# A change to a kernel

A Trainium2 kernel in raw Bass. Each change is traced through the code before it is run; then its result is given, and at the end why.

## The inputs

From the reference program:

~~~python
kernel_name = 'mk_pixart_seq_d1_seqx_r2_87c654'
~~~

The reference program's inputs, by name, type and shape:

~~~text
x: float32 [16, 224, 512]
cond_1024: float32 [16, 512]
ctx_1024: float32 [16, 750, 512]
L0_xcond_W_mod: float32 [512, 3072]
L0_xcond_b_mod: float32 [3072]
L0_xcond_W_qkv: float32 [512, 1536]
L0_xcond_b_qkv: float32 [1536]
L0_xcond_W_proj: float32 [512, 512]
L0_xcond_b_proj: float32 [512]
L0_xcond_W_qc: float32 [512, 512]
L0_xcond_b_qc: float32 [512]
L0_xcond_W_kvc: float32 [512, 1024]
L0_xcond_b_kvc: float32 [1024]
L0_xcond_W_cproj: float32 [512, 512]
L0_xcond_b_cproj: float32 [512]
L0_xcond_W_mlp1: float32 [512, 2048]
L0_xcond_b_mlp1: float32 [2048]
L0_xcond_W_mlp2: float32 [2048, 512]
L0_xcond_b_mlp2: float32 [512]
~~~

## The kernel

This version passes the check below. Parts that the changes do not touch are left out, as marked.

~~~python
from contextlib import ExitStack
import concourse.bass as bass
from concourse import mybir
ALU = mybir.AluOpType
ACT = mybir.ActivationFunctionType
F32 = mybir.dt.float32
F32R = mybir.dt.float32r
AX_X = mybir.AxisListType.X
P = 128
B, N, H = 16, 224, 512
S = 750
NH, HD = 16, 32
MLP = 4 * H
KC = H // P
HPG = P // HD
QT, QN = 2, N // 2
ST, SN = 6, S // 6
SHALF = (4 * SN, 2 * SN)
TERMS = 3
# ... lines 20 to 25 left out
class Batch:
    def __init__(self, c, i=0):
        self.c, self.i = c, i
        self.par = c % 2
    def plus(self, d):
        return Batch(self.c + d, self.i)
    def index(self):
        return self.i * 2 + self.c
    def n(self, per, k):
        return self.i * (2 * per) + (self.c * per + k)
    def pair(self, per, k=0):
        return self.i * per + ((self.c // 2) * per + k)
def wait(eng, sem, value):
    if not (isinstance(value, int) and value <= 0):
        eng.wait_ge(sem, value)
# ... lines 41 to 47 left out
def alloc(nc, ctx, phase):
# ... lines 49 to 53 left out
    def sem(name):
        sems.append(nc.alloc_semaphore(f"{phase}_{name}"))
        return sems[-1]
# ... lines 57 to 61 left out
class Room:
    def __init__(self, nc, phase, at, end):
        self.nc, self.phase, self.at, self.end = nc, phase, at, end
    def take(self, name, shape, dt=F32):
        words = 1
        for n in shape[1:]:
            words *= n
        at, self.at = self.at, self.at + (4 * words + 31) // 32 * 32
        assert self.at <= self.end
        return self.nc.alloc_sbuf_tensor_at(f"{self.phase}_{name}", list(shape), dt, offset=at)
class Seam:
    def __init__(self, sem, bkv):
        self.bkv, self.bkv_in = bkv, sem("bkv_in")
# ... lines 75 to 80 stand in the diff
               context, w_kvc, b_kvc_t, wqkv, wqkv_raw, wkv, wkv_raw, c_in, seam, ident, neg_half, eps):
    with ExitStack() as ctx:
        sb, ps, sem = alloc(nc, ctx, "self")
        wproj = [sb(f"wproj_{s}", [P, KC, H], F32R) for s in "hl"]
        wqc_at = nc.sbuf_base
        wqc = [sb(f"wqc_{s}", [P, KC, H], F32R) for s in "hl"]
# ... lines 87 to 91 left out
        x_at = nc.sbuf_base
        x_in = sb("x_in", [QN, QT, H])
        cond, cond_e, cond_d, cond_i, silu = (sb(name, [P, KC, B]) for name in ("cond", "cond_e", "cond_d", "cond_i", "silu"))
        ROWS = TERMS * HD + 2
        xv = sb("xv", [P, KC, N])
        xT = [sb(f"xT_{s}", [P, KC, N], F32R) for s in "hl"]
        late_at = nc.sbuf_base
        x_res = sb("x_res", [QN, QT, H])
        y = sb("y", [QN, QT, H])
        gate = sb("gate", [QN, H])
# ... lines 102 to 107 stand in the diff
        bm_gates = [nc.alloc_sbuf_tensor_at(f"self_bm_gates{n}", [B, H], F32, offset=oT_at + 4 * N * (1, KC + 1)[n]) for n in range(2)]
        wm_mlp = nc.alloc_sbuf_tensor_at("self_wm_mlp", [P, 2, KC, H], F32, offset=wqc_at)
        bm_t = sb("bm_t", [P, 2 * KC, B])
        nat = [sb(f"nat_{s}", [P, KC, N], F32R) for s in "hl"]
        natq = [sb(f"natq_{s}", [P, KC, N], F32R) for s in "hl"]
        kst_at = nc.sbuf_base
        kst = sb("kst", [ROWS, 2, HPG, KC, N], F32R)
        qst_at = nc.sbuf_base
        qst = sb("qst", [ROWS, 2, KC, HPG, N], F32R)
        wm = nc.alloc_sbuf_tensor_at("self_wm", [P, 2, KC, H], F32, offset=qst_at)
# ... lines 118 to 123 stand in the diff
        seam.vt = nc.alloc_sbuf_tensor_at("cross_vt0", [SN, ST, H], F32, offset=qst_at)
        vt = sb("vt", [QN, 2, QT, H])
        ones = sb("ones", [QN, HD])
        ou = sb("ou", [P, N])
        nmax = sb("nmax", [QN, 2, HPG, QT])
        mrow = [sb(f"mrow_{s}", [HPG * QT, QN], F32R) for s in "hl"]
        rb = sb("rb", [P, N])
        bqs, bqcs = sb("bqs", [P, KC]), sb("bqcs", [P, KC])
        st1, st2 = sb("st1", [QN, QT, 6]), sb("st2", [QN, QT, 6])
        turn = sb("turn", [1, 1])
        mv1, mv2 = sb("mv1", [QN, QT, 2]), sb("mv2", [QN, QT, 2])
# ... lines 135 to 149 left out
        k_ps, k_h, k_l = sem("k_ps"), sem("k_h"), sem("k_l")
# ... lines 151 to 153 left out
        k_stacked = [sem(f"k_stacked{p}") for p in range(2)]
        q_stacked = [sem(f"q_stacked{p}") for p in range(2)]
        first_q = [sem(f"first_q{j}") for j in range(HPG)]
        scored, maxed, m_h, m_ps, m_row, m_in = (sem(s) for s in ("scored", "maxed", "m_h", "m_ps", "m_row", "m_in"))
# ... lines 158 to 170 stand in the diff
        wm_in, w_in = [sem(f"wm_in{i}") for i in range(2, 6)], [sem(f"w_in{i}") for i in range(5 * KC)]
# ... lines 172 to 176 left out
        MOD = (SHIFT_A, SCALE_A, GATE_A, GATE_M, SHIFT_M, SCALE_M)
        mod_raw = [w[:, i] for w in (wm, wm_gates, wm_mlp) for i in range(2)]
        MOD_BANK = (sc_ps[0], sc_ps[1], or_ps, pj_ps[1], pj_ps[0], pj_ps[1])
        FIRST_TX = (tx_ps, or_ps)
# ... lines 181 to 185 left out
        STACK = 16 * HPG * TERMS
        LAG = 6
        block = ctx.enter_context(nc.Block())
        FILL = [[("c", 1, 1), ("k", 0, 0)], [("k", 0, 1)], [("k", 1, 0)], [("k", 1, 1)],
# ... lines 190 to 197 stand in the diff
        def exists(b, f):
# ... lines 199 to 201 left out
        def bank_free(b, kind, c):
# ... lines 203 to 206 left out
            if not before:
                return k_l, 0
# ... lines 209 to 233 left out
        def late(b, h, att, prv):
# ... lines 235 to 247 left out
        def _(sp):
# ... lines 249 to 260 left out
            def place_maxima(b, g):
                sp.wait_ge(m_row, b.n(KC, g + 1))
                for s in range(2):
                    sp.dma_start(qst[TERMS * HD + s:TERMS * HD + s + 1, b.par, g].bitcast(F32), mrow[s][:].bitcast(F32)).then_inc(m_in, 16)
# ... lines 265 to 279 left out
            def load_wkv():
                for k in range(KC):
                    sp.dma_start(wkv_raw[:, k], w_kvc[k * P:(k + 1) * P]).then_inc(wkv_in[k], 16)
            def load_context():
                for half in range(2):
                    sp.dma_start(c_in[:, 3 * half:3 * half + 3],
                                 context[0, 3 * half * SN:(3 * half + 3) * SN].rearrange("(t p) n -> p t n", p=SN)).then_inc(c_loaded[half], 16)
# ... lines 287 to 289 left out
            def load_first_mod(i):
                src = w_mod[:, MOD[i] * H:(MOD[i] + 1) * H].rearrange("(k p) n -> p k n", p=P)
                for half in range(2):
                    at = slice(2 * half, 2 * half + 2)
                    sp.dma_start(mod_raw[i][:, at], src[:, at]).then_inc(first_in[i][half], 16)
            def load_w(kind, src, at):
                for k in range(KC):
                    i = WEIGHTS[kind] + k
                    sp.dma_start(CHUNKS[i][0], src[k * P:(k + 1) * P, at:at + H]).then_inc(w_in[i], 16)
# ... lines 299 to 302 left out
            def body(b, att, nxt, prv, old):
# ... lines 304 to 311 left out
                if att:
                    place_maxima(b, 0)
                if b.c == 0:
                    load_mod(3)
                if nxt:
                    stack(a, k_l, nat, kst, k_stacked, (0, 1, 0))
                if att:
                    place_maxima(b, 1)
                if prv:
# ... lines 321 to 336 stand in the diff
                    store_gates()
# ... lines 338 to 349 left out
            load_x(Batch(1))
            for n, m in enumerate((GATE_A, GATE_M)):
                sp.dma_start(bm_gates[n][:], b_mod[m * H:(m + 1) * H].rearrange("(a n) -> a n", a=1).broadcast_to([B, H])).then_inc(bm_gates_in, 16)
            load_w("p", w_proj, 0)
            sp.dma_start(bproj[:], b_proj.rearrange("(a n) -> a n", a=1).broadcast_to([QN, H])).then_inc(bproj_in, 16)
# ... lines 355 to 362 stand in the diff
                pe.wait_ge(ready, b.n(2, 2))
                for k in range(2):
                    for t in range(QT):
                        at = k * N + t * QN
                        last = pe.transpose(bank[:, at:at + QN], src[:, t, (2 * c + k) * P:(2 * c + k + 1) * P], ident[0:QN, 0:QN])
# ... lines 368 to 371 left out
            def channels(kind, o, c, m, w, first_chunk, src, done, halves=None):
# ... lines 373 to 388 left out
            def score(b, h):
                if h == 0:
                    pe.wait_ge(k_stacked[b.par], b.pair(STACK, STACK))
                if h == 0 and b.c > 0:
                    pe.wait_ge(q_stacked[b.par], q_count(b))
                if h < HPG and b.c == 0:
                    pe.wait_ge(first_q[h], 16 * TERMS)
# ... lines 396 to 521 left out
            def body(b, att, nxt, prv, old):
                for h in range(NH):
# ... lines 524 to 535 left out
                        fill(b, *f)
                    if b.c == B - 1 and h in V_AT:
# ... lines 538 to 544 stand in the diff
                        modulation_rows(h - 9)
                    for o, g in late_group(b, h, att, prv):
                        pv(o, g)
                        sums(o, g)
                    for _, c, _, o in fills(b, h, ("tx",)):
# ... lines 550 to 556 stand in the diff
                    if b.c == 0 and h == NH - 1:
                        pe.wait_ge(v_done, Batch(1).n(2, 2))
# ... lines 559 to 565 left out
            trans(x_in, 0, xhat1, Batch(0), xT_ps, FIRST_TX[0])
# ... lines 567 to 583 left out
        def _(dve):
# ... lines 585 to 597 left out
            def modulate(b, c):
                bank = FIRST_TX[c] if b.c == 0 else tx_ps
# ... lines 600 to 628 left out
            def low_wkv(k):
                dve.wait_ge(wkv_h, k + 1)
                dve.tensor_tensor(wkv[1][:, k], wkv_raw[:, k], wkv[0][:, k].bitcast(F32), ALU.subtract).then_inc(wkv_l, 1)
# ... lines 632 to 650 left out
            def low_k(i):
                g, (c0, cn) = i // 2, KHALVES[i % 2]
                dve.wait_ge(seam.k_h, i + 1)
                dve.scalar_tensor_tensor(out=seam.nat[1][:, g, c0:c0 + cn], in0=k_bank(i)[:, 0:cn], scalar=seam.bkv[:, g:g + 1],
                                         in1=seam.nat[0][:, g, c0:c0 + cn].bitcast(F32), op0=ALU.add, op1=ALU.subtract).then_inc(seam.k_l, 1)
# ... lines 656 to 662 left out
            def split_maxima(b, g):
# ... lines 664 to 666 left out
                dve.tensor_copy(mrow[0][:], turned).then_inc(m_h, 1)
                dve.wait_ge(m_h, b.n(KC, g + 1))
                dve.tensor_tensor(mrow[1][:], turned, mrow[0][:].bitcast(F32), ALU.subtract).then_inc(m_row, 1)
            def normalize(b, g):
                dve.wait_ge(sum_ps, b.n(KC, g + 1))
                wait(dve, o_done, b.n(KC, g))
                dve.reciprocal(rb[:], or_ps[:, R0:R0 + N]).then_inc(inverted, 1)
                dve.wait_ge(pv_done, b.n(KC, g + 1))
                dve.wait_ge(inverted, b.n(KC, g + 1))
                dve.tensor_tensor(ou[:], or_ps[:, 0:N], rb[:], ALU.mult).then_inc(o_done, 1)
# ... lines 677 to 685 left out
            def body(b, att, nxt, prv, old):
                z, y2, far_b = b.plus(-1), b.plus(-2), b.plus(2)
                for h in range(NH):
# ... lines 689 to 694 left out
                    if h == NH - 1 and nxt:
# ... lines 696 to 701 stand in the diff
                        low_y(o, c)
# ... lines 703 to 729 left out
                    if b.c == B - 1 and h == 2:
# ... lines 731 to 738 stand in the diff
                        stats_context(1, 2 * (h - 12))
                        stats_context(1, 2 * (h - 12) + 1)
                    if b.c == B and h == 0:
# ... lines 742 to 750 stand in the diff
                dve.wait_ge(w_h, i + 1)
                dve.scalar_tensor_tensor(out=low, in0=raw, scalar=factor, in1=high.bitcast(F32), op0=ALU.mult,
# ... lines 753 to 787 left out
            dve.memset(kst[TERMS * HD:ROWS, 0].bitcast(F32), 1.0).then_inc(even_ones, 1)
# ... lines 789 to 826 left out
        def _(act):
            def apply_ln(b, t, src, dst, rs, nm, s_nmr, s_out):
                act.wait_ge(s_nmr, b.n(1, 1))
                act.activation(dst[:, t], src[:, t], ACT.Identity, bias=nm[:, t:t + 1], scale=rs[:, t:t + 1]).then_inc(s_out, 1)
            def high_wkv(k):
                act.wait_ge(wkv_in[k], 16)
                act.copy(wkv[0][:, k], wkv_raw[:, k]).then_inc(wkv_h, 1)
# ... lines 834 to 836 left out
            def high_context(o, t):
                act.wait_ge(seam.cT_ps, o * ST + t + 1)
                if o == 0 and t == 0:
                    act.wait_ge(v_ps, 2 * B)
# ... lines 841 to 851 stand in the diff
                    act.wait_ge(turned, NH * (B - 1))
                act.copy(seam.vt[:, t], v_bank(t)[0:SN, 0:H]).then_inc(seam.v_done, 1)
            def high_k(i):
                g, (c0, cn) = i // 2, KHALVES[i % 2]
                act.wait_ge(seam.k_ps, i + 1)
                if i == 0:
                    act.wait_ge(turned, NH * B)
                    act.wait_ge(seam.bkv_in, 16)
                act.activation(seam.nat[0][:, g, c0:c0 + cn], k_bank(i)[:, 0:cn], ACT.Identity, bias=seam.bkv[:, g:g + 1]).then_inc(seam.k_h, 1)
# ... lines 861 to 874 left out
            def exps(b, h):
# ... lines 876 to 879 left out
                act.activation(prT[:, slot(h)], st_ps[h % 2][0:QN, 0:QT * N].rearrange("p (k t) -> p k t", k=QT), ACT.Exp).then_inc(exped, 1)
            def high_o(b, g):
                if g == 0:
                    wait(act, proj_ps, b.n(2, 0))
                act.wait_ge(o_done, b.n(KC, g + 1))
                act.activation(oT[0][:, g], ou[:], ACT.Identity, bias=bqkv[:, 2 * KC + g:2 * KC + g + 1]).then_inc(oT_h, 1)
# ... lines 886 to 889 left out
            def evict(kind, c, part, o):
                if kind == "k" and part == 1:
                    if c == 0 and o.c == 0:
                        act.wait_ge(bias_scaled, 1)
                    if c == 0 and o.c > 0:
                        act.wait_ge(k_stacked[1 - o.par], o.plus(-1).pair(STACK, STACK))
                    highs(o, c, k_ps, k_h, bqkv, KC + 2 * c, nat)
                if kind == "q" and part == 1:
                    for j in range(HPG) if c == 0 and o.c == 1 else ():
                        act.wait_ge(first_q[j], 16 * TERMS)
                    if c == 0 and o.c > 1:
                        act.wait_ge(q_stacked[1 - o.par], q_count(o.plus(-1)))
                        wait(act, qc_out, o.n(32, -96))
                    highs(o, c, q_ps, q_h, bqs, 2 * c, natq)
                if kind == "c" and part == 1:
                    if c == 0:
                        near = min(o.c + 3, B - 1)
                        act.wait_ge(q_stacked[near % 2], q_count(Batch(near)))
                        wait(act, qc_out, o.n(32, 0))
# ... lines 909 to 911 left out
            def body(b, att, nxt, prv, old):
                z, y2 = b.plus(-1), b.plus(-2)
                for h in range(NH):
                    for o, l in late(b, h, att, prv):
# ... lines 916 to 921 stand in the diff
                        high_x(b.plus(2), h - 13)
# ... lines 923 to 928 left out
                    for t in range(QT) if old and h == 1 else ():
                        apply_ln(y2, t, y, x_res, rs2, nm2, nmr2, xhat2)
                    if b.c == 0 and 2 <= h < 2 + KC:
# ... lines 932 to 946 stand in the diff
                        keep_v(LATE_V_AT[h])
# ... lines 948 to 957 stand in the diff
                act.activation(high, raw, ACT.Identity, scale=factor).then_inc(w_h, 1)
            a = Batch(0)
            act.wait_ge(cond_in, 16)
            act.activation(cond_e[:], cond[:], ACT.Exp, scale=-1.0).then_inc(exp_done, 1)
            for t in range(QT):
# ... lines 963 to 979 left out
        def _(pool):
            def rstd(b, mv, ve, rs, s_mv, s_ve, s_rstd):
                pool.wait_ge(s_mv, b.n(1, 1))
                pool.tensor_tensor(ve[:], mv[:, :, 1], eps[0:QN, 0:QT], ALU.add).then_inc(s_ve, 1)
                pool.wait_ge(s_ve, b.n(1, 1))
                pool.tensor_tensor(rs[:], ve[:], neg_half[0:QN, 0:QT], ALU.pow).then_inc(s_rstd, 1)
# ... lines 986 to 990 left out
            def sum_p(b, h):
                g, j = h // HPG, slot(h)
                pool.wait_ge(exped, b.n(NH, h + 1))
                wait(pool, sum_ps, b.n(KC, g if h % HPG else g - 1))
                wait(pool, p_summed, b.n(NH, h))
                pool.tensor_tensor(psum[:, j], prT[:, j, 0], prT[:, j, 1], ALU.add).then_inc(p_summed, 1)
# ... lines 997 to 1014 left out
            def body(b, att, nxt, prv, old):
                a, z, y2, far_b = b.plus(1), b.plus(-1), b.plus(-2), b.plus(2)
                for h in range(NH):
# ... lines 1018 to 1036 left out
                    if h in (12, 13) and prv:
                        after_sums(b, h)
                        residual(z, h - 12)
                        pool.wait_ge(summed, z.n(2, h - 11))
# ... lines 1041 to 1043 left out
            pool.memset(ones[:], 1.0).then_inc(constant, 1)
# ... lines 1045 to 1048 left out
            pool.wait_ge(constant, 1)
            a = Batch(0)
            pool.memset(kst[TERMS * HD:ROWS, 1].bitcast(F32), 1.0).then_inc(odd_ones, 1)
# ... lines 1052 to 1059 left out
def cross_phase(nc, ctx_in_dram, qc, o_dram, wkv, c_in, seam, low_at, pieces, ident, neg_half, eps):
    with ExitStack() as ctx:
        sb, ps, sem = alloc(nc, ctx, "cross")
        ROWS = TERMS * HD + 2
# ... lines 1064 to 1085 stand in the diff
        even_ps = ps("even_ps")
        tr_ps = [ps(f"tr_ps{i}") for i in range(2)]
# ... lines 1088 to 1092 left out
        c_loaded = [sem(f"c_loaded{t}") for t in range(ST)]
        stats_done, mvs, vareps, rstd, nmr, chat = (sem(s) for s in ("stats_done", "mvs", "vareps", "rstd", "nmr", "chat"))
# ... lines 1095 to 1102 stand in the diff
        pv_done, sum_ps, inverted, o_done = (sem(s) for s in ("pv_done", "sum_ps", "inverted", "o_done"))
        o_out = [sem(f"o_out{i}") for i in range(2)]
        STACK, QSTACK = 16 * HPG * TERMS, 16 * TERMS
# ... lines 1106 to 1144 left out
            return latest(b, TURN_BANK[g], sum(len(FILL[h]) for h in range(step)) + len([f for f in FILL[step] if f[0] != "c"]))
        def place(b, fill):
# ... lines 1147 to 1156 stand in the diff
        def bank(h, c):
            return tr_ps[(h + c) % 2]
        def late(b, h, att, prv):
# ... lines 1160 to 1174 left out
        def _(sp):
            def load_c(b, t):
                wait(sp, cT_ps, b.n(ST, t + 1 - ST))
                src = ctx_in_dram[bass.ds(b.index(), 1), t * SN:(t + 1) * SN].rearrange("a p n -> (a p) n")
                sp.dma_start(c_in[:, t], src).then_inc(c_loaded[t], 16)
            def more(b):
# ... lines 1181 to 1186 stand in the diff
            def stack_k(b, g):
                sp.wait_ge(k_l, b.n(2 * KC, 2 * g + 2))
# ... lines 1189 to 1195 stand in the diff
                for s in range(2):
                    sp.dma_start(qst[g][TERMS * HD + s:TERMS * HD + s + 1].bitcast(F32), mrow[s][:].bitcast(F32)).then_inc(m_in, 16)
            def load_pieces(some):
                sp.wait_ge(v_ps, ST * B)
                for g in range(3):
                    sp.wait_ge(k_stacked[g], STACK * B)
                for i in some:
                    sp.dma_start(pieces[i][1], pieces[i][0]).then_inc(w_in[i], 16)
            def body(b, att, nxt, prv):
                a = b.plus(1)
                for g in (2, 3, 0, 1):
                    o = b if g >= 2 else a
                    if (att and not first(b)) if g >= 2 else nxt:
                        load_q(o, g)
                        stack_k(o, g)
                    for t in {0: (), 1: (3, 4), 2: (), 3: ()}[g] if more(b) else ():
                        load_c(b.plus(3), t)
                    if att:
                        place_maxima(b, (g + 2) % KC)
                    if b.c == B - 1:
                        load_pieces({2: range(0, 7), 3: range(7, 14), 0: range(14, len(pieces)), 1: ()}[g])
                    for t in {0: (0, 1, 2), 1: (5,), 2: (), 3: ()}[g] if more(b) else ():
# ... lines 1218 to 1231 stand in the diff
            def fill_(body_b, fill, halves=(0, 1)):
# ... lines 1233 to 1237 left out
                if kind == "c":
                    t, = where
                    wait(pe, chat, here(b).n(ST, t + 1))
                    for k in range(KC):
                        last = pe.transpose(place(body_b, fill)[:, k * SN:(k + 1) * SN], c_in[:, t, k * P:(k + 1) * P], ident[0:SN, 0:SN])
                    last.then_inc(cT_ps, 1)
                if kind == "k":
                    g, half = where
                    if 0 in halves:
                        pe.wait_ge(cT_l, b.n(ST, ST if half else 4))
                    c0, cn = KHALVES[half]
# ... lines 1249 to 1262 left out
            def turn_maxima(b, g):
# ... lines 1264 to 1266 left out
                pe.transpose((even_ps, odd_ps)[TURN_BANK[g]][0:HPG * QT, 0:QN], nmax[:, g % 2], ident[0:QN, 0:QN]).then_inc(m_ps, 1)
            def score(b, h, u):
                g, j = h // HPG, h % HPG
                if j == 0 and u == 0:
                    pe.wait_ge(k_stacked[g], b.n(STACK, STACK))
                    pe.wait_ge(q_stacked[g], b.n(QSTACK, QSTACK))
# ... lines 1273 to 1279 stand in the diff
                if b.c == 0 and h == 0 and c == 0:
                    pe.wait_ge(constant, 2)
                if j == 0 and c == 0:
                    pe.wait_ge(m_in, b.n(32 * KC, 32 * (g + 1)))
# ... lines 1284 to 1290 stand in the diff
                pe.wait_ge(exped, b.n(3 * NH, 3 * HPG * (g + 1)))
# ... lines 1292 to 1294 left out
                for kt in range(ST):
                    for j in range(HPG):
                        h = g * HPG + j
                        last = pe.matmul(or_ps[HD * j:HD * j + HD, 0:N], vt[b.par][:, kt, h * HD:h * HD + HD],
                                         prT[:, slot(h), kt], start=kt == 0, stop=kt == ST - 1)
                last.then_inc(pv_done, 1)
            def sums(b, g):
# ... lines 1302 to 1305 left out
                last.then_inc(sum_ps, 1)
            def whole_sums(g):
# ... lines 1308 to 1311 left out
                last.then_inc(sum_ps, 1)
# ... lines 1313 to 1355 left out
            for u in range(3):
                score(Batch(0), 0, u)
            bodies(pe, body)
# ... lines 1359 to 1365 stand in the diff
                dve.wait_ge(stats_done, here(b).n(ST, 3 * half + 3))
# ... lines 1367 to 1370 left out
            def neg_mean(b, half):
                dve.wait_ge(rstd, here(b).n(2, half + 1))
                at = slice(3 * half, 3 * half + 3)
                dve.scalar_tensor_tensor(out=nm[:, at], in0=mv[:, at, 0], scalar=-1.0, in1=rs[:, at], op0=ALU.mult, op1=ALU.mult).then_inc(nmr, 1)
            def low(b, fill):
# ... lines 1376 to 1383 left out
                if kind == "k":
                    g, half = where
                    c0, cn = KHALVES[half]
                    dve.wait_ge(k_h, b.n(2 * KC, 2 * g + half + 1))
                    dve.scalar_tensor_tensor(out=nat[1][:, g, c0:c0 + cn], in0=place(at_b, fill)[:, 0:cn], scalar=bkv[:, g:g + 1],
                                             in1=nat[0][:, g, c0:c0 + cn].bitcast(F32), op0=ALU.add, op1=ALU.subtract).then_inc(k_l, 1)
# ... lines 1390 to 1455 left out
        def _(act):
# ... lines 1457 to 1460 left out
            def high(b, fill):
                kind, *where = fill
                at_b, b = b, b.plus(OF[kind])
                if kind == "c":
# ... lines 1465 to 1468 left out
                    act.copy(cT[0][:, :, t * SN:(t + 1) * SN], place(at_b, fill)[:, 0:KC * SN].rearrange("p (k n) -> p k n", k=KC)).then_inc(cT_h, 1)
                if kind == "k":
                    g, half = where
                    c0, cn = KHALVES[half]
                    act.wait_ge(k_ps, b.n(2 * KC, 2 * g + half + 1))
                    if half == 0:
                        wait(act, k_stacked[g], b.n(STACK, 0))
                    act.activation(nat[0][:, g, c0:c0 + cn], place(at_b, fill)[:, 0:cn], ACT.Identity, bias=bkv[:, g:g + 1]).then_inc(k_h, 1)
                if kind == "v":
# ... lines 1478 to 1480 left out
                    act.copy(vt[b.par][:, t], place(at_b, fill)[0:SN, 0:H]).then_inc(v_done, 1)
# ... lines 1482 to 1492 left out
            def body(b, att, nxt, prv):
                for h in range(NH):
                    for c in range(ST // 2):
# ... lines 1496 to 1499 left out
                        for o, l in late(b, h, att, prv):
# ... lines 1501 to 1505 left out
                    if due(b, h, 5) is not None:
# ... lines 1507 to 1515 stand in the diff
            def inverse_std(b, half):
                at = slice(3 * half, 3 * half + 3)
                pool.wait_ge(mvs, here(b).n(2, half + 1))
                pool.tensor_tensor(ve[:, at], mv[:, at, 1], eps[0:SN, 0:3], ALU.add).then_inc(vareps, 1)
                pool.wait_ge(vareps, here(b).n(2, half + 1))
                pool.tensor_tensor(rs[:, at], ve[:, at], neg_half[0:SN, 0:3], ALU.pow).then_inc(rstd, 1)
            def store(b, g):
                pool.wait_ge(o_done, b.n(KC, g + 1))
                pool.dma_start(o_dram[g * P:(g + 1) * P, bass.ds(b.index(), 1)].rearrange("p a t -> p (a t)"), ou[:, g % 2]).then_inc(o_out[g % 2], 16)
            def sum_p(b, h):
                g, j = h // HPG, slot(h)
                pool.wait_ge(exped, b.n(3 * NH, 3 * h + 3))
                wait(pool, sum_ps, b.n(KC, g if h % HPG else g - 1))
# ... lines 1529 to 1533 left out
                pool.tensor_tensor(psum[:, j], part[:, 0], part[:, 1], ALU.add).then_inc(p_summed, 1)
            def body(b, att, nxt, prv):
                for h in range(NH):
                    for o, g in late_group(b, h - 3, att, prv):
                        store(o, g)
                    if far(b) and h in (4, 9):
                        inverse_std(b.plus(2), h // 9)
# ... lines 1541 to 1547 stand in the diff
                pool.wait_ge(o_out[i], 32 * B)
def mlp_phase(nc, x1, o_dram, b_vc_t, wcp, b_cproj, w1, b_mlp1_t, w_mlp2, b_mlp2, seam, low_at, gates, out, mod_t, ident, neg_half, eps):
# ... lines 1550 to 1553 left out
    with ExitStack() as ctx:
        sb, ps, sem = alloc(nc, ctx, "mlp")
        rows = lambda v: v.rearrange("(a n) -> a n", a=1).broadcast_to([P, H])
        low = Room(nc, "mlp", low_at, seam.x_at)
        w2 = [low.take("w2_h", [P, MC, H], F32R)]
        o_in = low.take("o_in", [P, KC, P])
        middle = Room(nc, "mlp", seam.x_at + 4 * MLP, seam.kst_at)
# ... lines 1561 to 1574 left out
        top = Room(nc, "mlp", seam.nat_at[1] + 4 * MLP, SBUF_END)
# ... lines 1576 to 1593 left out
        a_done, y_done, gated, summed, out_done = (sem(s) for s in ("a_done", "y_done", "gated", "summed", "out_done"))
# ... lines 1595 to 1619 left out
        FIRST_TURN = (h_ps[0], h_ps[1], c_ps, t_ps)
# ... lines 1621 to 1739 left out
        def _(dve):
# ... lines 1741 to 1777 left out
            def modulate(u):
# ... lines 1779 to 1781 left out
                bank = FIRST_TURN[t] if n == 0 else t_ps
# ... lines 1783 to 1931 left out
def build(nc, x, context, cond_t, w_mod, b_mod, w_qkv, b_qkv_t, w_proj, b_proj, w_qc, b_qc_t, w_kvc, b_kvc_t,
          w_cproj, b_cproj, w_mlp1, b_mlp1_t, w_mlp2, b_mlp2, out):
    x1 = nc.dram_tensor("x1", (B, N, H), F32, kind="Internal").ap()
    qc = nc.dram_tensor("qc", (B, 2, H, N), F32, kind="Internal").ap()
# ... lines 1936 to 1938 left out
        sb, ps, sem = alloc(nc, ctx, "shared")
# ... lines 1940 to 1942 left out
        seam = Seam(sem, sb("bkv", [P, 2 * KC]))
# ... lines 1944 to 1992 left out
~~~

## The check

Each version is built for the chip and then run in the instruction-level simulator with its race detector on. The run must end, and the outputs must be finite and agree with the reference within bounds. A version can fail by a data race, a semaphore race, a deadlock, NaN or inf, wrong values, a read of memory that it has not written, or a refusal by the build. The simulator fills memory that was never written with NaN and refuses most reads of bytes that still belong to an earlier tile.

## Change 1, to the kernel above

~~~diff
--- before.py
+++ after.py
@@ -75,6 +75,16 @@
         self.cT_ps, self.cT_h, self.cT_l = sem("cT_ps"), sem("cT_h"), sem("cT_l")
         self.k_ps, self.k_h, self.k_l = sem("k_ps"), sem("k_h"), sem("k_l")
         self.v_ps, self.v_done = sem("v_ps"), sem("v_done")
+        self.k_stacked, self.q_stacked = sem("k_stacked"), sem("q_stacked")
+        self.c_loaded = [sem(f"c_loaded{half}") for half in range(2)]
+        self.x1_out, self.qc_out = sem("x1_out"), sem("qc_out")
+def stack_first(eng, seam, qc, g, kst, qst, k_done, q_done):
+    for r, s in enumerate((0, 0, 1)):
+        src = qc[0, s, g * P:(g + 1) * P].rearrange("(j d) t -> d j t", d=HD)
+        eng.dma_start(qst[HD * r:HD * r + HD].bitcast(F32), src).then_inc(q_done, 16)
+    for j in range(HPG):
+        for r, s in enumerate((0, 1, 0)):
+            eng.dma_start(kst[j][HD * r:HD * r + HD].bitcast(F32), seam.nat[s][HD * j:HD * j + HD, g].bitcast(F32)).then_inc(k_done, 16)
 SBUF_END = 224 * 1024
 KHALVES = ((0, 376), (376, S - 376))
 def self_phase(nc, x, cond_t, w_mod, b_mod, w_qkv, b_qkv_t, w_proj, b_proj, w_qc, b_qc_t, gates, x1, qc, mod_t,
@@ -102,6 +112,7 @@
         yT = [sb(f"yT_{s}", [P, KC, N], F32R) for s in "hl"]
         oT_at = nc.sbuf_base
         oT = [sb(f"oT_{s}", [P, KC, N], F32R) for s in "hl"]
+        prT_at = nc.sbuf_base
         prT = sb("prT", [QN, HPG + 1, QT, N])
         psum = sb("psum", [QN, HPG + 1, N])
         wm_gates = nc.alloc_sbuf_tensor_at("self_wm_gates", [P, 2, KC, H], F32, offset=late_at)
@@ -118,6 +129,10 @@
         bm = nc.alloc_sbuf_tensor_at("self_bm", [B, 6 * H], F32, offset=qst_at + 8 * KC * H)
         qst_end = nc.sbuf_base
         seam.x_at, seam.kst_at, seam.qst_at, seam.qst_end = x_at, kst_at, qst_at, qst_end
+        seam.free_at = prT_at
+        seam.room = Room(nc, "cross", prT_at, kst_at)
+        seam.kst = seam.room.take("kst0", [TERMS * HD + 2, HPG, S], F32R)
+        seam.qst = seam.room.take("qst0", [TERMS * HD + 2, HPG, N], F32R)
         seam.nat_at = (qst_at - 4 * KC * S, qst_end - 4 * KC * S)
         seam.cT = [nc.alloc_sbuf_tensor_at(f"cross_cT_{s}", [P, KC, S], F32R, offset=at) for s, at in zip("hl", (x_at, kst_at))]
         seam.nat = [nc.alloc_sbuf_tensor_at(f"cross_nat_{s}", [P, KC, S], F32R, offset=at) for s, at in zip("hl", seam.nat_at)]
@@ -158,13 +173,13 @@
         turned, exped, p_summed, constant = (sem(s) for s in ("turned", "exped", "p_summed", "constant"))
         pv_done, sum_ps, inverted, o_done = (sem(s) for s in ("pv_done", "sum_ps", "inverted", "o_done"))
         oT_h, oT_l = sem("oT_h"), sem("oT_l")
-        proj_ps, proj_done, gated, summed, x1_out = (sem(s) for s in ("proj_ps", "proj_done", "gated", "summed", "x1_out"))
+        proj_ps, proj_done, gated, summed = (sem(s) for s in ("proj_ps", "proj_done", "gated", "summed"))
         yT_ps, yT_h, yT_l = sem("yT_ps"), sem("yT_h"), sem("yT_l")
-        qc_out = sem("qc_out")
+        x1_out, qc_out = seam.x1_out, seam.qc_out
         bias_scaled = sem("bias_scaled")
         wkv_in = [sem(f"wkv_in{k}") for k in range(KC)]
         wkv_h, wkv_l = sem("wkv_h"), sem("wkv_l")
-        c_loaded = [sem(f"c_loaded{half}") for half in range(2)]
+        c_loaded = seam.c_loaded
         stats_c, mvs_c, vareps_c, rstd_c, nmr_c, chat_c = (sem(s) for s in ("stats_c", "mvs_c", "vareps_c", "rstd_c", "nmr_c", "chat_c"))
         cond_in, x_first, bm_in, columns_in, bproj_in = (sem(s) for s in ("cond_in", "x_first", "bm_in", "columns_in", "bproj_in"))
         first_in = [[sem(f"first_in{i}{half}") for half in range(2)] for i in range(2)]
@@ -190,8 +205,9 @@
                 [("q", 0, 0), ("ty", 0, 0)], [("q", 0, 1), ("q", 1, 0), ("ty", 1, 0)], [("q", 1, 1)], [("v", 0, 0)],
                 [("v", 0, 1), ("v", 1, 0)], [("v", 1, 1)], [("p", 0, 0)], [("p", 0, 1), ("p", 1, 0)],
                 [("p", 1, 1), ("tx", 0, 0)], [("c", 0, 0), ("tx", 1, 0)], [("c", 0, 1)], [("c", 1, 0)]]
-        TILES_AT, NEXT_TILES_AT = {6: (0, 1), 7: (2, 3), 8: (4, 5)}, {10: (0, 1, 2), 11: (3, 4, 5)}
-        V_AT, LATE_V_AT, K_AT = {9: 0, 10: 1}, {0: 2, 1: 3, 2: 4, 3: 5}, {6: (0, 1), 7: (2, 3), 8: (4, 5), 9: (6, 7)}
+        TILES_AT, V_AT, LATE_V_AT = {6: (0, 1), 7: (2, 3), 8: (4, 5)}, {9: 0, 10: 1}, {0: 2, 1: 3, 2: 4, 3: 5}
+        K_AT = {(0, 7): (0,), (0, 8): (1,), (0, 12): (2, 3), (0, 13): (4,), (0, 14): (5,), (0, 15): (6,), (1, 0): (7,)}
+        NEXT_TILES_AT = {1: (0, 1, 2), 2: (3, 4, 5)}
         BANKS = [f for step in FILL for f in step if f[0][0] != "t" and f[2] == 0]
         def of(f):
             return -3 if f == ("c", 1, 1) else {"k": 1, "q": 1, "v": 1, "p": -1, "c": -2, "tx": 2, "ty": -2}[f[0]]
@@ -321,16 +337,21 @@
                     load_res(z)
                 if nxt:
                     stack(a, q_l, natq, qst, q_stacked, (0, 0, 1))
+                if att:
+                    place_maxima(b, 2)
                 if b.c == B - 2:
                     sp.wait_ge(v_ps, 2 * B)
                     load_context()
-                    load_wkv()
-                if att:
-                    place_maxima(b, 2)
+                if b.c == B:
+                    sp.wait_ge(sum_ps, KC * B)
+                    sp.wait_ge(seam.k_l, 2)
+                    stack_first(sp, seam, qc, 0, [seam.kst[:, j] for j in range(HPG)], seam.qst, seam.k_stacked, seam.q_stacked)
                 if prv:
                     store_x1(z)
                 if att:
                     place_maxima(b, 3)
+                if b.c == B - 2:
+                    load_wkv()
                 if b.c == 0:
                     load_mod(4)
                     load_mod(5)
@@ -355,8 +376,6 @@
             stack(Batch(0), k_l, nat, kst, k_stacked, (0, 1, 0))
             stack(Batch(0), q_l, natq, qst, q_stacked, (0, 0, 1))
             bodies(body)
-            sp.wait_ge(x1_out, 32 * B)
-            sp.wait_ge(qc_out, 32 * B)
         @block.tensor
         def _(pe):
             def trans(src, c, ready, b, done, bank=tx_ps):
@@ -538,7 +557,7 @@
                         cross_v(V_AT[h])
                     if b.c == B and h in LATE_V_AT:
                         cross_v(LATE_V_AT[h])
-                    for i in K_AT.get(h, ()) if b.c == B else ():
+                    for i in K_AT.get((b.c - B, h), ()):
                         cross_k(i)
                     if b.c == 1 and h in (13, 14):
                         pe.wait_ge(proj_done, h - 12)
@@ -550,7 +569,7 @@
                         turn_x(b, c, o)
                     for t in TILES_AT.get(h, ()) if b.c == B - 1 else ():
                         turn_context(0, t)
-                    for t in NEXT_TILES_AT.get(h, ()) if b.c == B else ():
+                    for t in NEXT_TILES_AT.get(h, ()) if b.c == B + 1 else ():
                         turn_context(1, t)
                     for _, c, _, o in fills(b, h, ("ty",)):
                         turn_y(b, c, o, att)
@@ -696,6 +715,8 @@
                         row_max(b.plus(1), 0)
                     for f in fills(b, h, "kqcpv")[1:]:
                         evict(*f)
+                    for i in K_AT.get((b.c - B, h), ()):
+                        low_k(i)
                     for _, c, _, o in fills(b, h, ("tx",)):
                         modulate(o, c)
                     for _, c, _, o in fills(b, h, ("ty",)):
@@ -731,8 +752,8 @@
                         aggregate_context(0)
                     if b.c == B - 1 and h == 4:
                         neg_mean_context(0)
-                    if b.c == B - 1 and 3 <= h < 3 + KC:
-                        low_wkv(h - 3)
+                    if b.c == B - 1 and 5 <= h < 5 + KC:
+                        low_wkv(h - 5)
                     for t in TILES_AT.get(h, ()) if b.c == B - 1 else ():
                         low_context(0, t)
                     if b.c == B - 1 and 12 <= h < 15:
@@ -742,9 +763,7 @@
                         aggregate_context(1)
                     if b.c == B and h == 2:
                         neg_mean_context(1)
-                    for i in K_AT.get(h, ()) if b.c == B else ():
-                        low_k(i)
-                    for t in NEXT_TILES_AT.get(h, ()) if b.c == B else ():
+                    for t in NEXT_TILES_AT.get(h, ()) if b.c == B + 1 else ():
                         low_context(1, t)
             def low_w(i):
                 raw, high, low, factor = CHUNKS[i]
@@ -841,11 +860,11 @@
                 if o == 1 and t == 0:
                     act.wait_ge(seam.k_ps, 2 * KC)
                 act.copy(seam.cT[0][:, :, t * SN:(t + 1) * SN], tile_bank(o, t)[:, 0:KC * SN].rearrange("p (k n) -> p k n", k=KC)).then_inc(seam.cT_h, 1)
-            def load_next_context():
-                act.wait_ge(seam.cT_ps, ST)
+            def load_next_context(o):
+                act.wait_ge(seam.cT_ps, ST * o)
                 for half in range(2):
                     act.dma_start(c_in[:, 3 * half:3 * half + 3],
-                                  context[1, 3 * half * SN:(3 * half + 3) * SN].rearrange("(t p) n -> p t n", p=SN)).then_inc(c_loaded[half], 16)
+                                  context[o, 3 * half * SN:(3 * half + 3) * SN].rearrange("(t p) n -> p t n", p=SN)).then_inc(c_loaded[half], 16)
             def keep_v(t):
                 act.wait_ge(seam.v_ps, t + 1)
                 if t == 0:
@@ -916,6 +935,8 @@
                         exps(o, l)
                     for f in fills(b, h, "kqvc"):
                         evict(*f)
+                    for i in K_AT.get((b.c - B, h), ()):
+                        high_k(i)
                     for _, c, _, o in fills(b, h, ("ty",)):
                         highs_y(o, c)
                     if far(b) and h in (13, 14):
@@ -932,15 +953,15 @@
                         high_w(3 * KC + h - 2)
                     if b.c == 2 and 5 <= h < 5 + KC:
                         high_w(4 * KC + h - 5)
-                    if b.c == B - 1 and 1 <= h < 1 + KC:
-                        high_wkv(h - 1)
-                    if b.c == B - 1 and h in (5, 6):
-                        for t in range(3 * (h - 5), 3 * (h - 4)):
+                    if b.c == B - 1 and 4 <= h < 4 + KC:
+                        high_wkv(h - 4)
+                    if b.c == B - 1 and h in (4, 5, 6):
+                        for t in range(2 * (h - 4), 2 * (h - 3)):
                             normalize_context(0, t)
                     for t in TILES_AT.get(h, ()) if b.c == B - 1 else ():
                         high_context(0, t)
                     if b.c == B - 1 and h == 8:
-                        load_next_context()
+                        load_next_context(1)
                     if b.c == B - 1 and h in V_AT:
                         keep_v(V_AT[h])
                     if b.c == B and h in LATE_V_AT:
@@ -948,10 +969,10 @@
                     if b.c == B and h in (4, 5):
                         for t in range(3 * (h - 4), 3 * (h - 3)):
                             normalize_context(1, t)
-                    for i in K_AT.get(h, ()) if b.c == B else ():
-                        high_k(i)
-                    for t in NEXT_TILES_AT.get(h, ()) if b.c == B else ():
+                    for t in NEXT_TILES_AT.get(h, ()) if b.c == B + 1 else ():
                         high_context(1, t)
+                    if b.c == B + 1 and h == 3:
+                        load_next_context(2)
             def high_w(i):
                 raw, high, _, factor = CHUNKS[i]
                 act.wait_ge(w_in[i], 16)
@@ -1064,22 +1085,27 @@
         bkv, cT, nat = seam.bkv, seam.cT, seam.nat
         low = Room(nc, "cross", low_at, seam.x_at)
         prT = low.take("prT", [SN, HPG + 1, ST, N])
-        qst = [low.take(f"qst{g}", [ROWS, HPG, N], F32R) for g in range(2)]
-        middle = Room(nc, "cross", seam.x_at + 4 * KC * S, seam.kst_at)
-        kst = middle.take("kst", [ROWS, KC, HPG, S], F32R)
-        qst += [middle.take(f"qst{g}", [ROWS, HPG, N], F32R) for g in range(2, 4)]
-        ou = middle.take("ou", [P, 2, N])
-        psum = Room(nc, "cross", seam.kst_at + 4 * KC * S, seam.nat_at[0]).take("psum", [SN, HPG + 1, N])
+        late = [low.take(f"qst{g}", [ROWS, HPG, N], F32R) for g in (2, 3)]
+        middle = Room(nc, "cross", seam.x_at + 4 * KC * S, seam.free_at)
+        kst = [seam.kst] + [middle.take(f"kst{g}", [ROWS, HPG, S], F32R) for g in (1, 2)]
+        kst = [[k[:, j] for j in range(HPG)] for k in kst]
+        psum = middle.take("psum", [SN, HPG + 1, N])
+        qst = [seam.qst, seam.room.take("qst1", [ROWS, HPG, N], F32R), *late]
+        fourth = [seam.room.take(f"kst3{j}", [ROWS, S], F32R) for j in range(3)]
+        spare = Room(nc, "cross", seam.kst_at + 4 * KC * S, seam.nat_at[0])
+        fourth.append(spare.take("kst33", [ROWS, S], F32R))
+        kst.append([k[:] for k in fourth])
+        rb = spare.take("rb", [P, N])
         small = Room(nc, "cross", seam.qst_at + 4 * ST * H, seam.nat_at[1])
+        ou = small.take("ou", [P, 2, N])
         part = small.take("part", [SN, 2, N])
-        rb = small.take("rb", [P, N])
-        mrow = [small.take(f"mrow_{s}", [HPG * QT, QN], F32R) for s in "hl"]
+        mrow = [spare.take("mrow_h", [HPG * QT, QN], F32R), small.take("mrow_l", [HPG * QT, QN], F32R)]
         parts = small.take("parts", [QN, 2, HPG, QT, 2])
         nmax = small.take("nmax", [QN, 2, HPG * QT])
-        ones = small.take("ones", [SN, HD])
         turn = small.take("turn", [1, 1])
         top = Room(nc, "cross", seam.qst_end, SBUF_END)
         vt = [seam.vt, top.take("vt1", [SN, ST, H])]
+        ones = top.take("ones", [SN, HD])
         st, mv = top.take("st", [SN, ST, 6]), top.take("mv", [SN, ST, 2])
         ve, rs, nm = top.take("ve", [SN, ST]), top.take("rs", [SN, ST]), top.take("nm", [SN, ST])
         sc_ps = [ps(f"sc_ps{u}") for u in range(3)]
@@ -1095,8 +1121,8 @@
         cT_ps, cT_h, cT_l = seam.cT_ps, seam.cT_h, seam.cT_l
         k_ps, k_h, k_l = seam.k_ps, seam.k_h, seam.k_l
         v_ps, v_done = seam.v_ps, seam.v_done
-        k_stacked = [sem(f"k_stacked{g}") for g in range(KC)]
-        q_stacked = [sem(f"q_stacked{g}") for g in range(KC)]
+        k_stacked = [seam.k_stacked] + [sem(f"k_stacked{g}") for g in range(1, KC)]
+        q_stacked = [seam.q_stacked] + [sem(f"q_stacked{g}") for g in range(1, KC)]
         scored = [sem(f"scored{u}") for u in range(3)]
         maxed, m_least, m_ps, m_h, m_row, m_in = (sem(s) for s in ("maxed", "m_least", "m_ps", "m_h", "m_row", "m_in"))
         st_ps, exped, pre_summed, p_summed, constant = (sem(s) for s in ("st_ps", "exped", "pre_summed", "p_summed", "constant"))
@@ -1147,10 +1173,6 @@
             return (even_ps, odd_ps)[ORDER.index(fill) % 2]
         def here(b):
             return b.plus(-2)
-        def first_stack(eng, g, r):
-            for j in range(HPG):
-                eng.dma_start(kst[HD * r:HD * r + HD, g, j].bitcast(F32),
-                              nat[(0, 1, 0)[r]][HD * j:HD * j + HD, g].bitcast(F32)).then_inc(k_stacked[g], 16)
         def due(b, h, lag):
             i = (b.c - (B - 1)) * NH + h - lag
             return i if 0 <= i < len(pieces) else None
@@ -1181,6 +1203,8 @@
                 return not (isinstance(b.i, int) and b.c > B - 4)
             def load_q(b, g):
                 wait(sp, st_ps, b.n(3 * NH, 3 * HPG * (g + 1) - 3 * NH))
+                if b.c == B - 1 and g == 0:
+                    sp.wait_ge(seam.qc_out, 32 * B)
                 for r, s in enumerate((0, 0, 1)):
                     src = qc[bass.ds(b.index(), 1), s, g * P:(g + 1) * P].rearrange("a (j d) t -> d (a j) t", d=HD)
                     sp.dma_start(qst[g][HD * r:HD * r + HD].bitcast(F32), src).then_inc(q_stacked[g], 16)
@@ -1189,7 +1213,7 @@
                 wait(sp, st_ps, b.n(3 * NH, 3 * HPG * (g + 1) - 3 * NH))
                 for j in range(HPG):
                     for r, s in enumerate((0, 1, 0)):
-                        sp.dma_start(kst[HD * r:HD * r + HD, g, j].bitcast(F32),
+                        sp.dma_start(kst[g][j][HD * r:HD * r + HD].bitcast(F32),
                                      nat[s][HD * j:HD * j + HD, g].bitcast(F32)).then_inc(k_stacked[g], 16)
             def place_maxima(b, g):
                 sp.wait_ge(m_row, b.n(KC, g + 1))
@@ -1218,14 +1242,13 @@
                         load_c(b.plus(3), t)
             def first(b):
                 return isinstance(b.i, int) and b.c == 0
-            for g in range(2):
+            sp.wait_ge(seam.x1_out, 32 * B)
+            stack_first(sp, seam, qc, 1, kst[1], qst[1], k_stacked[1], q_stacked[1])
+            for g in range(2, KC):
+                if g == 3:
+                    sp.wait_ge(seam.qc_out, 32 * B)
                 load_q(Batch(0), g)
-                first_stack(sp, g, 0)
-            for g in range(2, KC):
                 stack_k(Batch(0), g)
-                load_q(Batch(0), g)
-            for t in range(ST):
-                load_c(Batch(2), t)
             bodies(sp, body)
         @block.tensor
         def _(pe):
@@ -1273,7 +1296,7 @@
                 wait(pe, maxed, b.n(NH * 3, h * 3 + u - 2))
                 for t, c0, cn, at in UNITS[u]:
                     last = pe.matmul(sc_ps[u][0:QN, at:at + cn], qst[g][0:TERMS * HD, j, t * QN:(t + 1) * QN],
-                                     kst[0:TERMS * HD, g, j, c0:c0 + cn], start=True, stop=True)
+                                     kst[g][j][0:TERMS * HD, c0:c0 + cn], start=True, stop=True)
                 last.then_inc(scored[u], 1)
             def score_t(b, h, c):
                 g, j = h // HPG, h % HPG
@@ -1284,7 +1307,7 @@
                 wait(pe, exped, b.n(3 * NH, 3 * h + c - 1))
                 for m in range(2):
                     kt = 2 * c + m
-                    last = pe.matmul(bank(h, c)[0:SN, m * N:(m + 1) * N], kst[:, g, j, kt * SN:(kt + 1) * SN],
+                    last = pe.matmul(bank(h, c)[0:SN, m * N:(m + 1) * N], kst[g][j][:, kt * SN:(kt + 1) * SN],
                                      qst[g][:, j, :], start=True, stop=True)
                 last.then_inc(st_ps, 1)
             def pv(b, g):
@@ -1359,7 +1382,10 @@
         @block.vector
         def _(dve):
             def stats(b, t):
-                wait(dve, c_loaded[t], here(b).n(16, 16))
+                if b.c == 2:
+                    dve.wait_ge(seam.c_loaded[t // 3], 48)
+                else:
+                    dve.wait_ge(c_loaded[t], here(b).n(16, 0))
                 dve.bn_stats(st[:, t], c_in[:, t]).then_inc(stats_done, 1)
             def aggregate(b, half):
                 at = range(3 * half, 3 * half + 3)
@@ -1507,9 +1533,6 @@
                         high_piece(due(b, h, 5))
                     if far(b) and 8 <= h < 8 + ST:
                         apply_ln(b.plus(2), h - 8)
-            for g in range(2):
-                first_stack(act, g, 1)
-                first_stack(act, g, 2)
             bodies(act, body)
         @block.gpsimd
         def _(pool):
@@ -1541,7 +1564,10 @@
                     for o, l in late(b, h, att, prv):
                         if not whole(o, l):
                             sum_p(o, l)
-            pool.memset(kst[TERMS * HD:ROWS].bitcast(F32), 1.0).then_inc(constant, 1)
+            for g in range(KC):
+                for j in range(HPG):
+                    last = pool.memset(kst[g][j][TERMS * HD:ROWS].bitcast(F32), 1.0)
+            last.then_inc(constant, 1)
             pool.wait_ge(constant, 2)
             bodies(pool, body)
             for i in range(2):
~~~

### Trace

1. Hunks in order.
- Seam gains `k_stacked`, `q_stacked`, `c_loaded`, `x1_out`, `qc_out`; `stack_first` is new (3 query DMAs, 12 key DMAs).
- `prT_at`, `seam.room` over `prT_at..kst_at`; `kst0`, `qst0` are taken there.
- Self uses the seam semaphores in place of its own.
- `K_AT`, `NEXT_TILES_AT` are rekeyed.
- Self SP body: `place_maxima(b, 2)` moves earlier, `load_wkv` later, `stack_first` for group 0 at `b.c == B`.
- Self SP end: waits on `x1_out` and `qc_out` are removed.
- PE, DVE and ACT: cross_k/low_k/high_k steps move; wkv and context steps move; `load_next_context(o)` also loads batch 2.
- Cross layout: `kst` is split into four, `qst`, `psum`, `rb`, `ou`, `ones`, `mrow` are relocated.
- Cross SP prologue, `load_q`, `stats`, matmul operands, the ACT prologue and the Pool memset change.

2. Layout in bytes from `x_at`: x_in 0-4096, cond group to 5376, xv to 8960, xT to 16128, x_res to 20224, y to 24320, gate to 26368, yT to 33536, oT to 40704, which is `prT_at`. From `prT_at`: prT to 8960, psum to 13440, bm_t to 13952, nat to 21120, natq to 28288, which is `kst_at`.

3. Do the rooms fit? `seam.room` takes 12000 + 3584 + 3584 + 3·3008 = 28192 of 28288. `middle` runs from 12000 to 40704, 28704 bytes, and takes 24000 + 4480 = 28480. `spare` has 28672 - 12000 - 12000 = 4672 and takes 3008 + 896 + 448 = 4352. `small` has 16672 - 12288 = 4384 and takes 1792 + 1792 + 448 + 128 + 64 + 32 = 4256. `low` keeps one prT and two qst, as before. `top` grows by 128; its total depends on lines left out. Every sum that can be formed is under its assertion.

4. Are the semaphore counts of group 0 and 1 right? `stack_first` issues 12 key DMAs, 192 = STACK, and 3 query DMAs, 48 = QSTACK. `score` waits `k_stacked[g]` at `b.n(STACK, STACK)` = 192 and `q_stacked[g]` at 48 for batch 0. The lists place the seam semaphores at index 0. The counts agree.

5. May `stack_first` at `b.c == B` overwrite prT, psum, bm_t and nat_h? It first executes `sp.wait_ge(sum_ps, KC * B)`, 64, so every sum has finished; `pv(o, g)` precedes `sums(o, g)` on PE, and the Trainium skill's TensorE page says matmuls complete in program order, so prT is read out too. The last nat_h readers are the k stacking DMAs, and `score` waited `k_stacked` for batch 15 before those sums. Its sources come from `seam.k_l >= 2`, that is low_k(0) and low_k(1), both halves of group 0. The qc[0] rows: ACT passed `wait(act, qc_out, o.n(32, 0))` = 32 at o.c = 1 before high_k, so DRAM batch 0 has landed. These lines hold the new early write.

6. Can that wait stall the SP for ever? PE reaches cross_k(1) at h = 8 of B; SP has already issued `load_res(z)`, and `store_x1(z)` of batch 15 needs only residuals made at h 12 and 13. No instruction before h = 8 is printed as needing anything SP issues later. No cycle is visible; the bodies of cross_k and `k_bank` are left out.

7. Context of batch 2: `load_next_context(2)` at B+1, h = 3 waits `cT_ps` ≥ 12; PE does turn_context(1, ·) at h 1 and 2. `seam.c_loaded` goes 16, 32, 48. `stats` for `b.c == 2` waits 48 on half t // 3. Batch 3 waits `here(b).n(16, 0)` = 16, the first cross `load_c` of tile t. Those agree for plain integers. Whether the cross loop runs a dynamic body whose `b.plus(2).c` is also 2 is in the omitted `bodies`; `first(b)` tests `isinstance(b.i, int) and b.c == 0`, which leaves it possible, and such a body would skip the per-tile wait. It stays open.

8. The removed block: `sp.wait_ge(x1_out, 32 * B)` and `sp.wait_ge(qc_out, 32 * B)` at the end of self. They stood before the boundary between the blocks and so held every engine off the sources of those stores. Now both are waited only on SP in cross: x1_out before `stack_first(... 1 ...)`, qc_out before group 3. That covers SP's own DMAs into `kst1`, `qst1` and `kst3`. Does any other engine write those bytes first?

9. Pool does. Its cross prologue is
`for g in range(KC): for j in range(HPG): last = pool.memset(kst[g][j][TERMS * HD:ROWS].bitcast(F32), 1.0)`.
No wait comes before it in the printed lines; rows 96 and 97 are written in every kst.
- g = 3, j = 0..2 lie at 19168-22176, 22176-25184, 25184-28192 from `prT_at`. natq_h is 21120-24704 and natq_l 24704-28288. All three overlap natq.
- g = 1 lies at `x_at` + 12000..24000, across x_res 16128-20224 and y 20224-24320, whose 112 partitions include 96 and 97.

10. Who still reads natq then? ACT waits `q_stacked[near % 2]` and `qc_out` before it evicts kind "c", and kind "q" waits `qc_out` before writing natq; so natq feeds the qc store. The count 32 per batch means two DMAs, one per half. For batch 15 the last "c" chunk, `("c", 1, 1)` with offset -3, is evicted at b.c = 18, h = 0, so these stores are issued at the very end of self. ACT's highest printed wait, for o.c = 15, is 480, not 512. Thus the last two stores have no waiter except SP in cross.

11. Could the block boundary order them? An all-engine meeting orders instructions, but the Trainium skill's DMA page makes the full completion increment the sign that a DMA, such as each of these SP stores, has finished. SP's former waits carried that fact to the boundary and now come after it. Pool starts memsetting while SP waits at `seam.x1_out`; nothing printed links Pool to the last two increments of `qc_out`. Pool increments `constant` only after the last memset, and `pool.wait_ge(constant, 2)` comes later still. Twelve earlier memsets give the DMA time, but time is no ordering to a race detector.

12. The same question for x1: `store_x1` of batch 15 is issued at b.c = 16 and reads a residual buffer, in the region of x_res and y that kst1 covers. No printed Pool wait covers its completion; the exact source line is left out, so this stays open.

13. Other new accesses: `rb` and `mrow_h` lie in the self kst gap, whose readers ended with `turned`; the matmul operands `kst[g][j][0:96]` start at partition 0; memset at partition 96 into SBUF is legal for Pool. `ones` keeps its writer, which gives one of the two counts of `constant`. No NaN source shows.

14. Weighing: capacity, counts and early stacking hold on printed lines. The fault is the Pool memset of the kst3 ones rows over natq while the last qc stores may still be reading them; kst1 over the x1 store's source stays open. Step 7's open point would also be a race. The forecast is a data race at the start of cross; a Pool wait in omitted self lines would be the main way to escape it.

Verdict before the run: it fails with a data race (chance of passing: 17 in 100).

### Result

The version failed with a data race.

~~~text
RaceCondition: Single-core race (core 0)
WRITE(cross_kst30_14120) without proper synchronization with prior op READ(self_natq_h) that updates shared_qc_out to 496, but this WRITE only waited on shared_qc_out >= 480. The prior op is SDMA packets on HWDGE queue of SP (qSPDynamicHW) engines 0,1,2,3,4,5,6,7,8,9,10,11,12,13,14,15 (#681 on engine 0).
Prior Instruction I-983 :  SP DMACopy wait:S[self_c_l]>=32 out=[dt.float32@qc_set+3440640:[[224, 128], [28672, 4], [1, 224]]] in=[dt.float32@self_natq_h_set:[[896, 128], [224, 4], [1, 224]]] queue=qSPDynamicHW mode=Copy oob_is_err=True cce_op=AluOpType.bypass single_packet=False ant_dge_precooked=True  update:S[shared_qc_out]+=16
Current Instruction I-32360 :  PL Memset out=[dt.float32@cross_kst30_14120_set+72000:[[750, 2], [1, 750]]] mode=Const constant=1065353216 
~~~

## Trying a fix

Steps 8 to 11 found this fault. The message puts the Pool Memset of `cross_kst30` (I-32360) against the SP store reading `self_natq_h` (I-983). That store raises `shared_qc_out` to 496, while the Memset is covered only to 480. Pool needs 512; step 12 leaves `x1_out` open.

~~~diff
--- before.py
+++ after.py
@@ -1565,4 +1565,6 @@
                         if not whole(o, l):
                             sum_p(o, l)
+            pool.wait_ge(seam.x1_out, 32 * B)
+            pool.wait_ge(seam.qc_out, 32 * B)
             for g in range(KC):
                 for j in range(HPG):
~~~

Both waits ask for 512, the full count of two 16-increment stores for each of 16 batches, so every source is read before Pool fills a row. The stores were issued in the self phase and need nothing from Pool's cross code, so no deadlock is expected. SP keeps its early stacking and no space moves. The remaining risk is a hidden second race: the context wait of `stats` at `b.c == 2`, or another engine's first write over the x1 store's source. Chance of passing: 77 in 100.

The patched version passed the check.

The run confirms that both waits on Pool end the reported race without a deadlock; the patched version was not run on a chip. This is a cure: Pool needed the order that SP alone had. It gives up only the overlap of Pool's first memsets with the last stores; early stacking stays. No run tested the `x1_out` wait alone, and the store line behind it is left out, so its need is not proven.

## Why change 1 failed

The deciding rule is on the Trainium skill's DMA page: the full completion count is what shows that a DMA has finished, and here Pool had no other order after the last qc stores. Before the change SP waited for that count before the self block ended, and the old `kst` ended 1824 bytes below `natq_h`. A chip could therefore store 1.0 in place of query values if the store is late (not run); the code has no other order.

The trace in hindsight. Steps 8 to 11 decided it and hold. Step 10 rested on left-out lines for the `natq` source; the message confirms it. The pass of the patched version settles, for the simulator, the open point of step 7 and the possible stall of step 6. Step 12's x1 pair is not named, although the `kst1` memset comes earlier on Pool than the reported one; its source line is left out. The patched version also waits `seam.x1_out` on Pool, so that pair is closed there either way.

To carry over. When a change moves a DMA-completion wait from the end of one block to a single engine in the next, list every other engine's first accesses there and check whether any writes the DMA's source bytes, or reads or writes its destination bytes, with no order of its own after the completion, above all where buffers were moved too.
